# A change to a kernel

A Trainium2 kernel in raw Bass. Each change is traced through the code before it is run; then its result is given, and at the end why.

## The inputs

The reference program's inputs, by name, type and shape:

~~~text
L0_attn_inputs: float32 [2, 2048, 1024]
L0_attn_conv_w: float32 [3, 1024, 768]
L0_attn_conv_b: float32 [768]
L0_attn_wq: float32 [256, 16, 64]
L0_attn_bq: float32 [16, 64]
L0_attn_wk: float32 [256, 16, 64]
L0_attn_bk: float32 [16, 64]
L0_attn_wv: float32 [256, 16, 64]
L0_attn_bv: float32 [16, 64]
L0_attn_wo: float32 [16, 64, 256]
L0_attn_bo: float32 [256]
L0_attn_proj_w: float32 [256, 1024]
L0_attn_proj_b: float32 [1024]
L0_ffn_W_base: float32 [1024, 1024]
L0_ffn_b_base: float32 [1024]
L0_ffn_W_gate: float32 [8, 1024]
L0_ffn_W_thr: float32 [1, 1024]
L0_ffn_b_thr: float32 [1]
L0_ffn_A: float32 [8, 16, 1024]
L0_ffn_B: float32 [8, 1024, 16]
~~~

## The kernel

This version passes the check below. Parts that the changes do not touch are left out, as marked.

~~~python
import math
from collections import namedtuple
from contextlib import ExitStack
import numpy as np
import concourse.bass as bass
from concourse import mybir
F32 = mybir.dt.float32
F32R = mybir.dt.float32r
ALU = mybir.AluOpType
ACT = mybir.ActivationFunctionType
AX_X = mybir.AxisListType.X
P = 128
BATCH, SEQ, DM = 2, 2048, 1024
TOK = BATCH * SEQ
STAGES = 4
TAPS = 3
WB = 256
HEADS, DH = 16, 64
# ... lines 19 to 21 left out
ST = 512
NST = TOK // ST
ST_SEQ = SEQ // ST
BLK = ST // P
NBLK = TOK // P
CC = DM // P
CF = 3 * WB // P
KC = WB // P
HP = HEADS // 2
XS = 3
WCOLS = DM + ER + EXPERTS + 2
GATE0 = DM + ER
MAIN = 768
TAILW = WCOLS - MAIN
TAIL_PITCH = 512
TAIL_DM = DM - MAIN
BANKS = ((0, 384), (384, MAIN), (MAIN, WCOLS))
QUAD = 4
UT = 1024
UQ = UT // QUAD
NU = TOK // UT
CPG = 2
GRAN = CC // CPG
FP = CF // 2
# ... lines 46 to 59 left out
HI, LO = 0, 1
PASSES = ((HI, HI), (HI, LO), (LO, HI))
class AttentionStart:
    V, K, Q = (4, 6), (2, 4), (0, 2)
    WV, WK, WQ, WO = range(4)
    NW = KC * HE
    def __init__(self, ctx, nc):
        def sb(name, shape, dt):
            return ctx.enter_context(nc.sbuf_tensor(name, shape, dt))
        def sem(name):
            return ctx.enter_context(nc.semaphore(name))
        NW, TILE = self.NW, CF * ST
        self.banks = [ctx.enter_context(nc.psum_tensor(f"bank{chr(97 + i)}", [P, ST], F32)) for i in range(8)]
        self.arena = sb("weights", [P, ARENA], F32R)
        self.stages = sb("weight_stage", [P, 2 * WCOLS], F32)
        self.stage = self.stages[:, 0:NW]
        self.craw = sb("conv_tile", [P, CF, ST], F32)
        self.out = sb("features_out", [P, KC, ST], F32)
        self.mask = sb("causal_mask", [P, P], F32)
        self.ident = sb("identity", [P, P], F32)
        self.bq, self.bk = sb("q_bias", [P, HP], F32), sb("k_bias", [P, HP], F32)
# ... lines 81 to 83 left out
        self.cs = self.arena[:, 6 * NW:6 * NW + 2 * TILE].rearrange("p (i f n) -> p i f n", i=2, f=CF)
        self.bias_loaded = sem("attn_bias_loaded")
        self.wv_loaded, self.stage_loaded = sem("wv_loaded"), sem("weight_stage_loaded")
        self.w_hi, self.w_lo = sem("attn_w_hi"), sem("attn_w_lo")
        self.zeroed, self.masks = sem("attn_zeroed"), sem("attn_masks")
        self.c_loaded = sem("conv_tile_loaded")
        self.c_hi, self.c_lo = sem("conv_tile_hi"), sem("conv_tile_lo")
        self.stored = sem("stored")
        self.y_stored = [sem(f"conv_y_stored{i}") for i in range(2)]
        self.evac, self.fin_done = sem("conv_evacuated"), sem("conv_finished")
# ... lines 94 to 96 left out
    def at(self, name, shape, dt, offset):
        assert 0 <= offset and offset + 4 * math.prod(shape[1:]) <= 4 * SCRATCH, name
        return self.nc.alloc_sbuf_tensor_at(name, shape, dt, offset=self.base + offset)
def conv_phase(ctx, nc, xT, conv_w, conv_b, convT, attn, attn_w, q_bias, k_bias, v_bias, o_bias):
# ... lines 101 to 122 left out
    def sem(name):
        return ctx.enter_context(nc.semaphore(name))
# ... lines 125 to 136 left out
    bias = attn.at("conv_bias", [P, CF], F32, 80960)
# ... lines 138 to 155 left out
    w_hi, w_lo = sem("conv_w_hi"), sem("conv_w_lo")
# ... lines 157 to 170 left out
    evac, fin_done = attn.evac, attn.fin_done
    y_stored = attn.y_stored
    stored = attn.stored
    def sync(sp):
# ... lines 175 to 227 left out
        def load_first_tile():
# ... lines 229 to 231 left out
            for h in range(2):
                part = slice(h * CF // 2, (h + 1) * CF // 2)
# ... lines 234 to 301 left out
    def gpsimd(pool):
# ... lines 303 to 306 left out
        for r in range(QUAD):
            rows = mask4[:, r, :].rearrange("p (k n) -> p k n", k=QUAD)
# ... lines 309 to 313 left out
    def scalar(act):
# ... lines 315 to 333 left out
        def evacuate(u):
            s = u // NU
            for p in range(FP):
# ... lines 337 to 347 left out
                for f in range(2):
                    bank = acc[2 * p + f]
                    if s == 0:
                        last = nc.scalar.activation(dst[:, f], bank[:], ACT.Copy)
                    elif s == 1:
                        nc.scalar.activation(dst[:, f, 0, :], bank[:, 0, :], ACT.Identity, scale=-1.0 / 6.0,
                                             bias=bias[:, 2 * p + f:2 * p + f + 1])
# ... lines 355 to 400 left out
    def vector(dve):
# ... lines 402 to 408 left out
        def mix(j):
# ... lines 410 to 412 left out
            if s == 2:
                dve.wait_ge(t_loaded[j % 2], 16 * ((j - 2 * GRAN * NU) // 2 + 1))
                first = step(stt(t[:, 1], t[:, 2], -2.0, t[:, 0]), "x", x_step)
# ... lines 416 to 473 left out
        def finish_second(u, p, halves=(0, 1)):
# ... lines 475 to 571 left out
        attn.finish_conv = finish_second
    def tensor(pe):
# ... lines 574 to 586 left out
        for u in range(U):
            for g in range(GRAN):
# ... lines 589 to 592 left out
                if u % NU == 0 and g < GRAN - 1:
                    for c in chunks:
                        if j == 0:
                            pe.wait_ge(first_lo if c == 0 else x_lo, 1)
                        pe.wait_ge(first_w_lo if c == 0 and j == 0 else w_lo,
                                   1 if c == 0 and j == 0 else CC * (u // NU) + c + 1)
                        for f in range(CF):
                            if j == 0 and c == 0 and f == CF // 2:
                                pe.wait_ge(w_lo, 1)
# ... lines 602 to 604 left out
                else:
                    if u % NU == 0:
                        pe.wait_ge(w_lo, CC * (u // NU + 1))
# ... lines 608 to 615 left out
class FfnStart:
    LAST_TAILS = 2
    def __init__(self, ctx, nc, attn, proj_w, ffn_w, lora_b):
        def sem(name):
            return ctx.enter_context(nc.semaphore(name))
        def parts(a, n):
            return attn.arena[:, a:a + 2 * n].rearrange("p (i n) -> p i n", i=2)
        qk = attn.at("q_and_k", [P, 2, 2, ST], F32, 0)
        self.k, self.q = qk[:, 0, :, :], qk[:, 1, :, :]
        second, kept = attn.start[1], CC - self.LAST_TAILS
        spare = second + 2 * MAIN * CC
        near = (attn.start[attn.WO] - spare) // (2 * TAIL_PITCH)
        tails = [attn.arena[:, spare:spare + near * 2 * TAIL_PITCH].rearrange("p (k i n) -> p k i n", k=near, i=2),
                 attn.at("tail_weights", [P, kept - near, 2, TAIL_PITCH], F32R, 45376),
# ... lines 630 to 637 stand in the diff
        self.stage = [attn.stages[:, i * WCOLS:(i + 1) * WCOLS] for i in range(2)]
        self.stage += [attn.at(f"weight_stage{i}", [P, WCOLS], F32, a)[:] for i, a in ((2, 61760), (3, 66432))]
        f = [(ffn_w[k], ((self.wt[k], MAIN, WCOLS), (self.wf[k], 0, MAIN)), WCOLS) for k in range(CC)]
# ... lines 641 to 646 stand in the diff
        self.yr = raw[:, 2 * DM:2 * DM + 2 * KC * P].rearrange("p (i k n) -> p i k n", i=2, k=KC)
        self.ys = attn.at("y_split", [P, 2, 2, KC, P], F32R, 71488)
        self.pb = attn.at("proj_b_rows", [P, DM], F32, 75584)
        self.w_loaded = [sem(f"ffn_w_loaded{i}") for i in range(STAGES)]
        self.w_hi = sem("ffn_w_hi")
        self.w_lo = [sem(f"ffn_w_lo{n}") for n in range(len(self.weights))]
# ... lines 653 to 656 left out
        self.y_hi, self.y_lo = sem("y_hi"), sem("y_lo")
        self.attn_stored = attn.stored
        self.proj_done = sem("proj_done")
        self.res1_ready = sem("res1_ready")
# ... lines 661 to 666 left out
        self.ln_step = [sem(f"ln{k + 1}_step") for k in range(2)]
        self.var_ready = [sem(f"ln{k + 1}_var_ready") for k in range(2)]
        self.rstd_ready = [sem(f"ln{k + 1}_rstd_ready") for k in range(2)]
# ... lines 670 to 676 stand in the diff
            last = nc.scalar.activation(dst[:, HI, :], self.stage[n % STAGES][:, a:b], ACT.Copy, scale=scale)
        return last
    def split_low(self, eng, n):
        for dst, a, b in self.weights[n][1]:
            last = eng.tensor_tensor(dst[:, LO, :], self.stage[n % STAGES][:, a:b], dst[:, HI, :].bitcast(F32),
                                     ALU.subtract)
        return last
    def project_half(self, nc, i, par, h, bank):
        n = 0
        for kc in range(KC):
            for a, b in PASSES:
                mm = nc.tensor.matmul(bank[:], self.ys[:, par, a, kc, :], self.wp[kc][:, b, h * ST:(h + 1) * ST],
                                      start=(n == 0), stop=(n == 5))
                n += 1
        mm.then_inc(self.proj_done, 1)
    def add_half(self, nc, dve, i, par, h, bank, res):
        if h == 0:
            dve.wait_ge(self.xb_ready, i + 1)
        dve.wait_ge(self.proj_done, 2 * i + h + 1)
        cols = slice(h * ST, (h + 1) * ST)
        nc.vector.tensor_tensor(res[:, cols], bank[:], self.xt[:, par, cols], ALU.add).then_inc(self.res1_ready, 1)
    def ln_stats(self, nc, dve, i, k, src):
        step = self.ln_step[k]
        for h in range(2):
            nc.vector.bn_stats(self.stats[:, k, h, :], src[:, h * ST:(h + 1) * ST]).then_inc(step, 1)
        dve.wait_ge(step, self.LN_STEPS * i + 2)
        dve.sem_inc(self.stats_seen, 1)
        nc.vector.bn_aggr(self.mv[:, k, :], self.stats[:, k, :, :]).then_inc(step, 1)
    def ln_apply(self, nc, dve, i, k, src, dst, ready):
        dve.wait_ge(self.ln_step[k], self.LN_STEPS * i + 3)
        dve.wait_ge(self.rstd_ready[k], i + 1)
        nc.vector.tensor_scalar(dst, src, self.mv[:, k, 0:1], self.rstd[:, k:k + 1], ALU.subtract,
                                ALU.mult).then_inc(ready, 1)
# ... lines 710 to 715 left out
def attention_phase(ctx, nc, convT, attn, yT, ffn, x, y_blocks, proj_b):
    PAIRS = NST * HP
    def sem(name):
        return ctx.enter_context(nc.semaphore(name))
    w, cs, craw = attn.w, attn.cs, attn.craw
    mask, ident = attn.mask, attn.ident
    bq, bk, bv, bo = attn.bq, attn.bk, attn.bv, attn.bo
    v = attn.at("v_heads", [P, BLK, HE], F32, 8192)
    q, k = ffn.q, ffn.k
    probs = attn.at("scores_and_probs", [P, 2, 2 * BLK, P], F32, 24576)
    top = attn.at("score_max", [P, 2, 2 * BLK], F32, SCORE_SMALL)
    ntop = attn.at("score_neg_max", [P, 2, 2 * BLK], F32, SCORE_SMALL + 64)
# ... lines 728 to 739 stand in the diff
        return w[n][:, part, :].rearrange("p (k n) -> p k n", k=KC)[:, kc, cols]
    def wo(part, s, cols):
        return w[attn.WO][:, part, :].rearrange("p (k n) -> p k n", k=HP)[:, s, cols]
    w_hi, w_lo = attn.w_hi, attn.w_lo
    c_loaded, c_hi, c_lo = attn.c_loaded, attn.c_hi, attn.c_lo
    v_done, v_ready = sem("v_done"), sem("v_ready")
    qk_done = sem("qk_done")
    q_ready, k_ready = sem("q_ready"), sem("k_ready")
    s_done = sem("scores_done")
    scores_seen = sem("scores_seen")
    masked = sem("scores_masked")
    ntop_ready = sem("neg_max_ready")
    exps, inv_ready, normed = sem("exps"), sem("inv_sum_ready"), sem("probs_normed")
    t_done, t0_ready, t1_ready = sem("probsT_done"), sem("probsT0_ready"), sem("probsT1_ready")
# ... lines 754 to 761 stand in the diff
        return not isinstance(t, int) or 0 <= pair(t, s) < PAIRS
    def tiles(eng, tile):
        tile(0)
        with eng.Fori(1, NST - 1) as t:
            tile(t)
# ... lines 767 to 779 stand in the diff
        def load_conv(t):
            sp.wait_ge(c_lo, 3 * t)
            for h in range(2):
                part = slice(h * CF // 2, (h + 1) * CF // 2)
                sp.dma_start(craw[:, part, :], convT[t][:, part, :]).then_inc(c_loaded, 16)
        def store(t):
            sp.wait_ge(y_ready, KC * t + KC)
            sp.dma_start(yT[t], y).then_inc(stored, 16)
        for i in range(2):
            sp.wait_ge(attn.y_stored[i], 32 * NU * FP // 2)
        load_conv(1)
        with sp.Fori(1, NST - 1) as t:
            store(t - 1)
            load_conv(t + 1)
        sp.wait_ge(c_lo, 3 * NST)
        sp.wait_ge(stored, 16 * (MASK_STORES + 1))
        for i in range(2):
            sp.dma_start(ffn.yr[:, i, :, :], y_blocks[i]).then_inc(ffn.y_loaded[i], 16)
            sp.dma_start(ffn.xt[:, i, :], x[i]).then_inc(ffn.x_loaded[i], 16)
        sp.dma_start(ffn.pb[:], proj_b.partition_broadcast(P)).then_inc(ffn.pb_loaded, 16)
        for n, (src, _, cols) in enumerate(ffn.weights):
            if n == ffn.AFTER_V:
                store(NST - 2)
            if n >= STAGES:
                sp.wait_ge(ffn.w_lo[n - STAGES], 1)
            sp.dma_start(ffn.stage[n % STAGES][:, 0:cols], src).then_inc(ffn.w_loaded[n % STAGES], 16)
        store(NST - 1)
    def gpsimd(pool):
# ... lines 808 to 810 left out
        with pool.Fori(1, NST) as t:
            for n, (a, b) in ((0, V), (2, Q)):
                pool.wait_ge(c_hi, 3 * t + n + 1)
                pool.wait_ge(c_lo, 3 * t + n)
                nc.gpsimd.tensor_tensor(cs[:, LO, a:b, :], craw[:, a:b, :], cs[:, HI, a:b, :].bitcast(F32),
                                        ALU.subtract).then_inc(c_lo, 1)
        pool.wait_ge(ffn.pb_loaded, 16)
        for i in range(2):
            pool.wait_ge(ffn.x_loaded[i], 16)
            nc.gpsimd.tensor_tensor(ffn.xt[:, i, :], ffn.xt[:, i, :], ffn.pb[:], ALU.add).then_inc(ffn.xb_ready, 1)
        for n in POOL_SHARE:
            if n == AFTER_SCORES_SEEN:
                pool.wait_ge(ntop_ready, 2 * PAIRS)
            if n == ROOT_AHEAD:
                ffn.inverse_root(nc, pool, 0, 0)
            pool.wait_ge(ffn.w_hi, n + 1)
            ffn.split_low(nc.gpsimd, n).then_inc(ffn.w_lo[n], 1)
    def scalar(act):
# ... lines 829 to 840 stand in the diff
                for i in range(h * BLK, (h + 1) * BLK):
                    last = nc.scalar.activation(probs[:, s % 2, i, :], probs[:, s % 2, i, :], ACT.Exp,
# ... lines 843 to 854 stand in the diff
                act.wait_ge(y_done, KC * t + m + 1)
                nc.scalar.activation(y[:, m, :], ps_y[m][:], ACT.Identity, bias=bo[:, m:m + 1]).then_inc(y_ready, 1)
        def split_ffn(n):
            act.wait_ge(ffn.w_loaded[n % STAGES], 16 * (n // STAGES + 1))
            if n >= ffn.AFTER_V:
# ... lines 860 to 865 stand in the diff
        def split_y():
# ... lines 867 to 914 stand in the diff
        def split_k(t):
            a, b = K
            dve.wait_ge(c_hi, 3 * t + 2)
# ... lines 918 to 935 stand in the diff
                nc.vector.tensor_scalar(ntop[:, s % 2, half], top[:, s % 2, half], -SCORE_SCALE, None,
                                        ALU.mult).then_inc(ntop_ready, 1)
        def normalize(g, s):
            dve.wait_ge(exps, g + 1)
            nc.vector.reciprocal(inv[:, s % 2, :], total[:, s % 2, :]).then_inc(inv_ready, 1)
            dve.wait_ge(inv_ready, g + 1)
# ... lines 942 to 953 stand in the diff
            ffn.split_low(nc.vector, n).then_inc(ffn.w_lo[n], 1)
        def split_b():
            raw, hi, lo = ffn.stage[0][:, 0:DM], ffn.wb[:, HI, :].bitcast(F32), ffn.wb[:, LO, :]
            dve.wait_ge(ffn.w_hi, 1)
            nc.vector.scalar_tensor_tensor(out=lo, in0=raw, scalar=SCALING, in1=hi, op0=ALU.mult,
                                           op1=ALU.subtract).then_inc(ffn.w_lo[0], 1)
        def split_y():
            for i in range(2):
# ... lines 962 to 1023 stand in the diff
                    last = nc.tensor.matmul(bank[:], cs[:, a, V[0] + kc, b * P:(b + 1) * P], wqkv(attn.WV, c, kc, cols),
# ... lines 1025 to 1079 stand in the diff
            if s == 0 and not first:
                pe.wait_ge(y_ready, KC * t)
            for m in range(KC):
                for i, (a, c) in enumerate(PASSES):
                    last = nc.tensor.matmul(ps_y[m][:], wo(a, s, slice(m * P, (m + 1) * P)), oT[:, s % 2, c, :],
# ... lines 1085 to 1145 stand in the diff
        return ctx.enter_context(nc.semaphore(name))
    wp, wf, wt, wb = ffn.wp, ffn.wf, ffn.wt, ffn.wb
    pb, bb = ffn.pb, attn.at("base_b_rows", [P, DM], F32, 36928)
    bt = attn.at("thr_b", [P, 2], F32, 32768)
    ident = attn.ident
    xt, yr, ys = ffn.xt, ffn.yr, ffn.ys
# ... lines 1152 to 1171 left out
    xb_ready, y_hi, y_lo = ffn.xb_ready, ffn.y_hi, ffn.y_lo
    proj_done, res1_ready, x1_ready = ffn.proj_done, ffn.res1_ready, ffn.x1_ready
# ... lines 1174 to 1195 left out
    def sync(sp):
        def load(i, par):
            sp.wait_ge(res1_ready, 2 * i - 2)
            sp.dma_start(xt[:, par, :], x[i]).then_inc(x_loaded[par], 16)
            sp.wait_ge(y_lo, i - 1)
# ... lines 1201 to 1205 left out
            if not last(n, 3):
                load(i + 3, 1 - par)
            if n != 0:
                store(i - 1, 1 - par)
# ... lines 1210 to 1215 stand in the diff
        for par in range(2):
            sp.wait_ge(stored[par], 16 * (NBLK // 2))
    def gpsimd(pool):
        def add_proj_b(i, par):
            pool.wait_ge(x_loaded[par], 8 * (i - par) + 16)
            nc.gpsimd.tensor_tensor(xt[:, par, :], xt[:, par, :], pb[:], ALU.add).then_inc(xb_ready, 1)
        def add_base_b(i, par, reuse):
            pool.wait_ge(x1_ready, i + 1)
# ... lines 1224 to 1238 left out
        pool.wait_ge(ffn.w_hi, 10)
        ffn.split_low(nc.gpsimd, 9).then_inc(ffn.w_lo[9], 1)
        windows(pool, window)
        ffn.inverse_root(nc, pool, NBLK - 1, 1)
    def scalar(act):
        def split_y(i, par):
            act.wait_ge(y_loaded[par], 8 * (i - par) + 16)
            act.wait_ge(proj_done, 2 * (i - 1))
            nc.scalar.activation(ys[:, par, HI, :, :], yr[:, par, :, :], ACT.Copy).then_inc(y_hi, 1)
        def gate_exps(i):
# ... lines 1249 to 1251 left out
            nc.scalar.activation(den[:, 1:2], hg[:, ER + EXPERTS:ER + EXPERTS + 1], ACT.Exp, scale=-1.0,
                                 bias=bt[:, 1:2]).then_inc(ge_ready, 1)
        def split_hT(i, par):
            act.wait_ge(hT_done, i + 1)
            nc.scalar.activation(hT[:, HI, :], ps_f[par][0][:, HT0:HT0 + P], ACT.Copy).then_inc(hT_hi, 1)
# ... lines 1257 to 1273 left out
    def vector(dve):
        def first_norm(i, par, reuse, banks=ps_a, first=False):
# ... lines 1276 to 1301 left out
        def split_y(i, par):
            dve.wait_ge(y_hi, i + 1)
            nc.vector.tensor_tensor(ys[:, par, LO, :, :], yr[:, par, :, :], ys[:, par, HI, :, :].bitcast(F32),
                                    ALU.subtract).then_inc(y_lo, 1)
# ... lines 1306 to 1338 left out
        def split_xT(i, par):
            for h in range(2):
                dve.wait_ge(xT_hi, 2 * i + h + 1)
                part = slice(4 * h, 4 * h + 4)
# ... lines 1343 to 1361 left out
    def tensor(pe):
        def project(i, par, banks=ps_a):
            pe.wait_ge(y_lo, i + 1)
            if not (isinstance(i, int) and i < 2):
                pe.wait_ge(xT_lo, 2 * i)
            for h in range(2):
                ffn.project_half(nc, i, par, h, banks[h])
        def transpose_x1(i, par):
            pe.wait_ge(x1_ready, i + 1)
# ... lines 1371 to 1375 left out
        def base(i, par, n, kcs):
            a0, b0 = BANKS[n]
            for kc in kcs:
                if n == 2 and isinstance(i, int) and i == 0:
                    pe.wait_ge(ffn.w_lo[ffn.AFTER_QK + kc], 1)
                for k, (a, b) in enumerate(PASSES):
                    weight = wt[kc][:, b, :] if n == 2 else wf[kc][:, b, a0:b0]
# ... lines 1383 to 1391 left out
        def experts(i, par):
            pe.wait_ge(hT_lo, i + 1)
            for n, (a0, b0) in enumerate(BANKS):
                b0 = min(b0, DM)
                for k, (a, b) in enumerate(PASSES):
                    mm = nc.tensor.matmul(ps_f[par][n][:, 0:b0 - a0], hT[:, a, :], wb[:, b, a0:b0],
                                          start=False, stop=(k == 2), skip_group_check=True)
            mm.then_inc(base_done, 1)
        def window(i, par, n):
            pe.wait_ge(xT_lo, 2 * i + 2)
# ... lines 1402 to 1407 stand in the diff
            base(i, par, 1, range(CC // 2))
            transpose_h(i, par)
            base(i, par, 1, range(CC // 2, CC))
            if not last(n, 2):
# ... lines 1412 to 1419 stand in the diff
def build(nc, ins, out):
    convT = nc.dram_tensor("convT_scratch", [NST, P, CF, ST], F32).ap()
    yT = nc.dram_tensor("yT_scratch", [P, KC, TOK], F32).ap()
    with ExitStack() as ctx:
        attn = AttentionStart(ctx, nc)
        ffn = FfnStart(ctx, nc, attn, ins["proj_w"], ins["ffn_w"], ins["lora_b"])
        with ExitStack() as both:
            conv = conv_phase(both, nc, ins["xT"], ins["conv_w"], ins["conv_b"], convT, attn, ins["attn_w"],
                              ins["q_bias"], ins["k_bias"], ins["v_bias"], ins["o_bias"])
            attention = attention_phase(both, nc, convT, attn, TileColumns(yT, ST), ffn, ins["x"], TileColumns(yT, P),
# ... lines 1430 to 1505 left out
~~~

## The check

Each version is built for the chip and then run in the instruction-level simulator with its race detector on. The run must end, and the outputs must be finite and agree with the reference within bounds. A version can fail by a data race, a semaphore race, a deadlock, NaN or inf, wrong values, a read of memory that it has not written, or a refusal by the build. The simulator fills memory that was never written with NaN and refuses most reads of bytes that still belong to an earlier tile.

## Change 1, to the kernel above

~~~diff
--- before.py
+++ after.py
@@ -630,8 +630,9 @@
                  attn.at("last_tail_weights", [P, self.LAST_TAILS, 2, TAIL_PITCH], F32R, 320)]
         self.wp = [parts(attn.start[attn.WV] + 2 * DM * k, DM) for k in range(KC)]
         self.wf = [parts(second + 2 * MAIN * k, MAIN) for k in range(CC)]
-        self.wt = [tail[:, k, :, 0:TAILW] for tail, count in zip(tails, (near, kept - near, self.LAST_TAILS))
-                   for k in range(count)]
+        order = [(0, k) for k in range(near)] + [(1, k) for k in range(1, kept - near)] + [(1, 0)]
+        order += [(2, k) for k in range(self.LAST_TAILS)]
+        self.wt = [tails[n][:, k, :, 0:TAILW] for n, k in order]
         self.wb = parts(attn.start[attn.WO] + 2 * attn.NW, DM)
         wo = attn.start[attn.WO]
         self.x1T = attn.arena[:, wo:wo + 4 * DM].rearrange("p (i h k n) -> p i h k n", i=2, h=2, k=CC)
@@ -641,6 +642,7 @@
         p = [(proj_w[k], ((self.wp[k], 0, DM),), DM) for k in range(KC)]
         self.weights = [(lora_b, ((self.wb, 0, DM),), DM)] + p + f
         self.AFTER_V, self.AFTER_QK = 1, 1 + KC
+        self.AFTER_HEADS = self.AFTER_QK + kept - 1
         self.AFTER_SCORES = len(self.weights) - self.LAST_TAILS
         raw = attn.craw[:].rearrange("p f n -> p (f n)")
         self.xt = raw[:, 0:2 * DM].rearrange("p (i n) -> p i n", i=2)
@@ -670,7 +672,7 @@
         self.stats_seen = sem("ln_stats_seen")
         self.x1_ready = sem("x1_ready")
         self.first_x1 = attn.bv
-        self.banks_of_1 = attn.banks[6], attn.banks[5]
+        self.banks_of_1 = attn.banks[2], attn.banks[3]
     LN_STEPS = 3
     def split_high(self, nc, n, scale=1.0):
         for dst, a, b in self.weights[n][1]:
@@ -728,12 +730,15 @@
     total = attn.at("prob_sum", [P, 2, 2 * BLK], F32, SCORE_SMALL + 128)
     inv = attn.at("prob_inv_sum", [P, 2, 2 * BLK], F32, SCORE_SMALL + 192)
     oT = attn.at("heads_out", [P, 2, 2, ST], F32R, 36928)
-    probsT = attn.at("probs_T", [P, 2, ST], F32, 32768)
+    probsT = [attn.at(f"probs_T{i}", [P, 2, ST], F32, a) for i, a in enumerate((32768, 45376))]
     y = attn.out[:, 0:KC, :]
-    ps_qt, ps_kt = attn.banks[0], attn.banks[7]
-    ps_s = attn.banks[1:3]
-    ps_o, ps_v = attn.banks[3], attn.banks[6]
     ps_y = attn.banks[4:6]
+    ps_s = (attn.banks[0], attn.banks[1]), (attn.banks[2], attn.banks[3])
+    ps_k, ps_q = (attn.banks[0], attn.banks[2]), (attn.banks[1], attn.banks[3])
+    ps_t = (attn.banks[0], attn.banks[1]), (attn.banks[3], attn.banks[6])
+    ps_o, ps_v = attn.banks[6:8], (attn.banks[2], attn.banks[7])
+    FIRST_KQ = {0: (attn.banks[7], attn.banks[0]), 1: (attn.banks[7], attn.banks[0]), 2: attn.banks[4:6]}
+    FIRST_V = (attn.banks[6], attn.banks[6], attn.banks[6], attn.banks[7])
     def rows(j):
         return slice(j * DH, (j + 1) * DH)
     def wqkv(n, part, kc, cols):
@@ -754,8 +759,8 @@
     o_done, o_hi, o_lo = sem("heads_out_done"), sem("heads_out_hi"), sem("heads_out_lo")
     y_done, y_ready, stored = sem("attn_out_done"), sem("attn_out_ready"), attn.stored
     V, K, Q = attn.V, attn.K, attn.Q
-    V_SPLIT, QK_SPLIT = 4, 5
-    LAST_SUMS = (1, 2)
+    STEPS = HP // 2
+    LAST_STEP = STEPS - 1
     def pair(t, s):
         return HP * t + s
     def exists(t, s):
@@ -767,13 +772,9 @@
         tile(NST - 1)
     def is_last(t):
         return isinstance(t, int) and t == NST - 1
-    FFN_STEPS = ((0,), (), (), (1,), (2,), (4,), (), (6, 7))
-    FFN_AHEAD = {(HP - 3, "heads"): 3, (HP - 1, "probsT"): 5}
-    POOL_SHARE, AFTER_SCORES_SEEN, ROOT_AHEAD = range(1, 8), 4, 6
-    PROJECT_STEP = HP - 2
+    POOL_SHARE, AFTER_SCORES_SEEN, ROOT_AHEAD = range(1, 8), 4, 4
     ffn.y_ready, ffn.Y_COUNT = y_ready, KC * NST
-    first_res = probs[:, 0, :, :].rearrange("p n k -> p (n k)")
-    Y_STEP = 2
+    first_res = ffn.xt[:, 0, :]
     def v_group(t, s):
         return pair(t, s) + BLK, s % BLK, slice(ST, 2 * ST) if s < BLK else slice(0, ST)
     def sync(sp):
@@ -829,12 +830,12 @@
         def split(parts):
             for a, b in parts:
                 nc.scalar.activation(cs[:, HI, a:b, :], craw[:, a:b, :], ACT.Copy).then_inc(c_hi, 1)
-        def q_out(g, s):
+        def kq_out(g, s, first=False):
+            bank_k, bank_q = FIRST_KQ[g] if first else (ps_k[s % 2], ps_q[s % 2])
+            act.wait_ge(qk_done, 2 * g + 1)
+            nc.scalar.activation(k[:, s % 2, :], bank_k[:], ACT.Identity, bias=bk[:, s:s + 1]).then_inc(k_ready, 1)
             act.wait_ge(qk_done, 2 * g + 2)
-            nc.scalar.activation(q[:, s % 2, :], ps_qt[:], ACT.Identity, bias=bq[:, s:s + 1]).then_inc(q_ready, 1)
-        def k_out(g, s):
-            act.wait_ge(qk_done, 2 * g + 1)
-            nc.scalar.activation(k[:, s % 2, :], ps_kt[:], ACT.Identity, bias=bk[:, s:s + 1]).then_inc(k_ready, 1)
+            nc.scalar.activation(q[:, s % 2, :], bank_q[:], ACT.Identity, bias=bq[:, s:s + 1]).then_inc(q_ready, 1)
         def exp(g, s):
             for h in range(2):
                 act.wait_ge(ntop_ready, 2 * g + h + 1)
@@ -843,12 +844,12 @@
                                                 bias=ntop[:, s % 2, i:i + 1], scale=SCORE_SCALE,
                                                 accum_out=total[:, s % 2, i:i + 1])
             last.then_inc(exps, 1)
-        def probsT_out(g):
+        def probsT_out(g, s):
             act.wait_ge(t_done, 2 * g + 1)
-            nc.scalar.activation(probsT[:, 0, :], ps_qt[:], ACT.Copy).then_inc(t0_ready, 1)
+            nc.scalar.activation(probsT[s % 2][:, 0, :], ps_t[s % 2][0][:], ACT.Copy).then_inc(t0_ready, 1)
         def heads_out(g, s):
             act.wait_ge(o_done, g + 1)
-            nc.scalar.activation(oT[:, s % 2, HI, :], ps_o[:], ACT.Copy).then_inc(o_hi, 1)
+            nc.scalar.activation(oT[:, s % 2, HI, :], ps_o[s % 2][:], ACT.Copy).then_inc(o_hi, 1)
         def out(t):
             act.wait_ge(stored, 16 * (MASK_STORES + t))
             for m in range(KC):
@@ -860,6 +861,8 @@
                 act.wait_ge(v_done, PAIRS)
             if n >= ffn.AFTER_QK:
                 act.wait_ge(qk_done, 2 * PAIRS)
+            if n >= ffn.AFTER_HEADS:
+                act.wait_ge(o_done, PAIRS)
             if n >= ffn.AFTER_SCORES:
                 act.wait_ge(s_done, 2 * PAIRS)
             ffn.split_high(nc, n, SCALING if n == 0 else 1.0).then_inc(ffn.w_hi, 1)
@@ -867,48 +870,71 @@
             for i in range(2):
                 act.wait_ge(ffn.y_loaded[i], 16)
                 nc.scalar.activation(ffn.ys[:, i, HI, :, :], ffn.yr[:, i, :, :], ACT.Copy).then_inc(ffn.y_hi, 1)
+        def last_steps(t):
+            for m in (STEPS - 2, STEPS - 1):
+                a, s = pair(t, 2 * m), 2 * m
+                if m == STEPS - 2:
+                    probsT_out(a, s)
+                    probsT_out(a + 1, s + 1)
+                    split_ffn(3)
+                    exp(a + 2, s + 2)
+                    heads_out(a, s)
+                    heads_out(a + 1, s + 1)
+                    exp(a + 3, s + 3)
+                    split_ffn(4)
+                else:
+                    probsT_out(a, s)
+                    split_ffn(5)
+                    probsT_out(a + 1, s + 1)
+                    heads_out(a, s)
+                    heads_out(a + 1, s + 1)
+                    for n in (6, 7, 8):
+                        split_ffn(n)
         def tile(t):
-            for s in range(HP):
-                if s == V_SPLIT and exists(t, HP):
+            for m in range(STEPS):
+                a, s = pair(t, 2 * m), 2 * m
+                if is_last(t) and m == STEPS - 2:
+                    last_steps(t)
+                    return
+                probsT_out(a, s)
+                probsT_out(a + 1, s + 1)
+                if m == 0 and exists(t, -1):
+                    out(t - 1)
+                exp(a + 2, (s + 2) % HP)
+                if isinstance(t, int) and t == 0 and m == 0:
+                    act.wait_ge(attn.fin_done, 2 * NU * FP - 1)
+                heads_out(a, s)
+                heads_out(a + 1, s + 1)
+                if m == 1 and exists(t, HP):
                     act.wait_ge(c_loaded, 32 * (t + 2))
-                    act.wait_ge(v_done, pair(t, s) + BLK)
+                    act.wait_ge(v_done, pair(t, BLK) + BLK)
                     split([V])
-                if s == 2 and exists(t, -1):
-                    out(t - 1)
-                if exists(t, s + 2):
-                    k_out(pair(t, s + 2), (s + 2) % HP)
-                    q_out(pair(t, s + 2), (s + 2) % HP)
-                if s == QK_SPLIT and exists(t, HP):
+                if exists(t, s + 4):
+                    kq_out(a + 4, (s + 4) % HP)
+                exp(a + 3, (s + 3) % HP)
+                if exists(t, s + 4):
+                    kq_out(a + 5, (s + 5) % HP)
+                if m == 1 and exists(t, HP):
                     act.wait_ge(qk_done, 2 * pair(t, HP))
                     split([K, Q])
-                if isinstance(t, int) and t == 0 and s == 1:
-                    act.wait_ge(attn.fin_done, 2 * NU * FP - 1)
-                if is_last(t) and (s, "heads") in FFN_AHEAD:
-                    split_ffn(FFN_AHEAD[s, "heads"])
-                if exists(t, s - 1):
-                    heads_out(pair(t, s - 1), s - 1)
-                if is_last(t) and (s, "probsT") in FFN_AHEAD:
-                    split_ffn(FFN_AHEAD[s, "probsT"])
-                probsT_out(pair(t, s))
-                if exists(t, s + 1):
-                    exp(pair(t, s + 1), s + 1)
-                if isinstance(t, int) and t == 0 and s == HP - 1:
+                if isinstance(t, int) and t == 0 and m == LAST_STEP:
                     act.wait_ge(attn.fin_done, 2 * NU * FP)
-                if is_last(t):
-                    for n in FFN_STEPS[s]:
-                        split_ffn(n)
-                    if s == Y_STEP:
-                        split_y()
+                if is_last(t) and m == 0:
+                    split_ffn(0)
+                if is_last(t) and m == 1:
+                    split_ffn(1)
+                    split_ffn(2)
+                    split_y()
         act.wait_ge(attn.bias_loaded, 64)
-        for g in range(2):
-            k_out(g, g)
-            q_out(g, g)
+        kq_out(0, 0, True)
+        kq_out(1, 1, True)
+        exp(0, 0)
+        kq_out(2, 2, True)
+        exp(1, 1)
+        kq_out(3, 3)
         act.wait_ge(attn.stage_loaded, 48)
         nc.scalar.activation(w[attn.WO][:, HI, :], attn.stage, ACT.Copy).then_inc(w_hi, 1)
-        exp(0, 0)
         tiles(act, tile)
-        heads_out(PAIRS - 1, HP - 1)
-        split_ffn(8)
         out(NST - 1)
         ffn.split_rest = lambda: [split_ffn(n) for n in (9, 10)]
     def vector(dve):
@@ -918,18 +944,18 @@
             dve.wait_ge(c_lo, 3 * t + 1)
             nc.vector.tensor_tensor(cs[:, LO, a:b, :], craw[:, a:b, :], cs[:, HI, a:b, :].bitcast(F32),
                                     ALU.subtract).then_inc(c_lo, 1)
-        def v_out(n, b, cols, bank=ps_v):
+        def v_out(n, b, cols, bank):
             dve.wait_ge(v_done, n + 1)
             nc.vector.tensor_tensor(v[:, b, cols], bank[:], bv[:, cols], ALU.add).then_inc(v_ready, 1)
-        def mask_max(g, s, halves=(0, 1)):
-            for h in halves:
+        def mask_max(g, s):
+            for h in range(2):
                 dve.wait_ge(s_done, 2 * g + h + 1)
                 dve.sem_inc(scores_seen, 1)
                 half = slice(h * BLK, (h + 1) * BLK)
                 for n in range(BLK):
                     i = h * BLK + n
                     last = nc.vector.tensor_tensor_reduce(
-                        out=probs[:, s % 2, i, :], in0=ps_s[h][:, n * P:(n + 1) * P], in1=mask[:], scale=1.0,
+                        out=probs[:, s % 2, i, :], in0=ps_s[s % 2][h][:, n * P:(n + 1) * P], in1=mask[:], scale=1.0,
                         scalar=LOWEST, op0=ALU.add, op1=ALU.max, accum_out=top[:, s % 2, i:i + 1])
                 last.then_inc(masked, 1)
                 dve.wait_ge(masked, 2 * g + h + 1)
@@ -942,12 +968,12 @@
             nc.vector.tensor_tensor(probs[:, s % 2, :, :], probs[:, s % 2, :, :],
                                     inv[:, s % 2, :].unsqueeze(2).broadcast_to([P, 2 * BLK, P]),
                                     ALU.mult).then_inc(normed, 1)
-        def probsT_out(g):
+        def probsT_out(g, s):
             dve.wait_ge(t_done, 2 * g + 2)
-            nc.vector.tensor_copy(probsT[:, 1, :], ps_kt[:]).then_inc(t1_ready, 1)
+            nc.vector.tensor_copy(probsT[s % 2][:, 1, :], ps_t[s % 2][1][:]).then_inc(t1_ready, 1)
         def heads_out(g, s):
             dve.wait_ge(o_hi, g + 1)
-            nc.vector.tensor_tensor(oT[:, s % 2, LO, :], ps_o[:], oT[:, s % 2, HI, :].bitcast(F32),
+            nc.vector.tensor_tensor(oT[:, s % 2, LO, :], ps_o[s % 2][:], oT[:, s % 2, HI, :].bitcast(F32),
                                     ALU.subtract).then_inc(o_lo, 1)
         def split_ffn(n):
             dve.wait_ge(ffn.w_hi, n + 1)
@@ -962,62 +988,75 @@
                 dve.wait_ge(ffn.y_hi, i + 1)
                 nc.vector.tensor_tensor(ffn.ys[:, i, LO, :, :], ffn.yr[:, i, :, :],
                                         ffn.ys[:, i, HI, :, :].bitcast(F32), ALU.subtract).then_inc(ffn.y_lo, 1)
-        def last_pairs(t):
-            s = HP - 2
-            normalize(pair(t, s), s)
-            mask_max(pair(t, s + 1), s + 1, (0,))
-            probsT_out(pair(t, s))
-            heads_out(pair(t, s - 1), s - 1)
-            mask_max(pair(t, s + 1), s + 1, (1,))
-            ffn.add_half(nc, dve, 0, 0, 0, ps_v, first_res)
-            normalize(pair(t, s + 1), s + 1)
-            heads_out(pair(t, s), s)
-            ffn.add_half(nc, dve, 0, 0, 1, ps_v, first_res)
-            probsT_out(pair(t, s + 1))
+        def split_wo():
+            dve.wait_ge(w_hi, attn.WO + 1)
+            nc.vector.tensor_tensor(w[attn.WO][:, LO, :], attn.stage, w[attn.WO][:, HI, :].bitcast(F32),
+                                    ALU.subtract).then_inc(w_lo, 1)
+        def last_steps(t):
+            a, s = pair(t, HP - 4), HP - 4
+            probsT_out(a, s)
+            probsT_out(a + 1, s + 1)
+            mask_max(a + 2, s + 2)
+            mask_max(a + 3, s + 3)
+            heads_out(a, s)
+            heads_out(a + 1, s + 1)
+            ffn.add_half(nc, dve, 0, 0, 0, attn.banks[0], first_res)
+            ffn.add_half(nc, dve, 0, 0, 1, attn.banks[1], first_res)
+            normalize(a + 2, s + 2)
+            normalize(a + 3, s + 3)
+            probsT_out(a + 2, s + 2)
+            probsT_out(a + 3, s + 3)
+            ffn.ln_stats(nc, dve, 0, 0, first_res)
+            heads_out(a + 2, s + 2)
+            heads_out(a + 3, s + 3)
         def tile(t):
-            for s in range(HP):
-                if is_last(t) and s == HP - 2:
-                    last_pairs(t)
+            for m in range(STEPS):
+                a, s = pair(t, 2 * m), 2 * m
+                if is_last(t) and m == STEPS - 2:
+                    last_steps(t)
                     return
-                normalize(pair(t, s), s)
-                if isinstance(t, int) and t == 0 and s in LAST_SUMS:
-                    attn.finish_conv(3 * NU - 1, 2, (s - LAST_SUMS[0],))
-                if exists(t, s + 1):
-                    mask_max(pair(t, s + 1), s + 1)
-                if s == QK_SPLIT and exists(t, HP):
+                values = s < BLK or exists(t, HP)
+                zero = isinstance(t, int) and t == 0 and m == 0
+                probsT_out(a, s)
+                if values:
+                    v_out(*v_group(t, s), ps_v[0])
+                probsT_out(a + 1, s + 1)
+                if values:
+                    v_out(*v_group(t, s + 1), ps_v[1])
+                mask_max(a + 2, (s + 2) % HP)
+                mask_max(a + 3, (s + 3) % HP)
+                heads_out(a, s)
+                heads_out(a + 1, s + 1)
+                if zero:
+                    split_wo()
+                normalize(a + 2, (s + 2) % HP)
+                if zero:
+                    attn.finish_conv(3 * NU - 1, 2, (1,))
+                normalize(a + 3, (s + 3) % HP)
+                if m == 1 and exists(t, HP):
                     split_k(t + 1)
-                probsT_out(pair(t, s))
-                if s < BLK or exists(t, HP):
-                    v_out(*v_group(t, s))
-                if exists(t, s - 1):
-                    heads_out(pair(t, s - 1), s - 1)
-                if is_last(t):
-                    if s == 0:
-                        split_b()
-                    if s == Y_STEP:
-                        split_y()
+                if is_last(t) and m == 0:
+                    split_b()
+                if is_last(t) and m == 1:
+                    split_y()
         dve.wait_ge(attn.bias_loaded, 64)
-        v_out(0, 0, slice(0, ST))
+        v_out(0, 0, slice(0, ST), FIRST_V[0])
         attn.finish_conv(3 * NU - 1, 1)
-        v_out(1, 1, slice(0, ST))
+        v_out(1, 1, slice(0, ST), FIRST_V[1])
         dve.wait_ge(stored, 16 * MASK_STORES)
+        v_out(2, 2, slice(0, ST), FIRST_V[2])
         mask_max(0, 0)
-        v_out(2, 2, slice(0, ST))
-        v_out(3, 3, slice(0, ST), ps_o)
-        dve.wait_ge(w_hi, attn.WO + 1)
-        nc.vector.tensor_tensor(w[attn.WO][:, LO, :], attn.stage, w[attn.WO][:, HI, :].bitcast(F32),
-                                ALU.subtract).then_inc(w_lo, 1)
+        mask_max(1, 1)
+        v_out(3, 3, slice(0, ST), FIRST_V[3])
+        normalize(0, 0)
+        attn.finish_conv(3 * NU - 1, 2, (0,))
+        normalize(1, 1)
         tiles(dve, tile)
-        dve.wait_ge(ffn.res1_ready, 2)
-        ffn.ln_stats(nc, dve, 0, 0, first_res)
-        heads_out(PAIRS - 1, HP - 1)
         dve.wait_ge(v_ready, PAIRS)
         ffn.ln_apply(nc, dve, 0, 0, first_res, ffn.first_x1[:], ffn.x1_ready)
         split_ffn(8)
     def tensor(pe):
-        def project_v(n, b, cols, bank=ps_v):
-            if not (isinstance(n, int) and n == 0) and bank is ps_v:
-                pe.wait_ge(v_ready, n)
+        def project_v(n, b, cols, bank):
             i = 0
             for kc in range(KC):
                 for a, c in PASSES:
@@ -1025,55 +1064,46 @@
                                             start=(i == 0), stop=(i == 5))
                     i += 1
             last.then_inc(v_done, 1)
-        def project_qk(g, s, copied=None, count=0, t=None, ready=None):
-            for n, (weight, part, out) in enumerate(((attn.WK, K, ps_kt), (attn.WQ, Q, ps_qt))):
-                if copied is not None:
-                    pe.wait_ge(copied[n], count)
+        def project(weight, part, out, s):
+            i = 0
+            for kc in range(KC):
+                for a, c in PASSES:
+                    last = nc.tensor.matmul(out[:], wqkv(weight, a, kc, slice(s * P, (s + 1) * P)),
+                                            cs[:, c, part[0] + kc, :], start=(i == 0), stop=(i == 5))
+                    i += 1
+            last.then_inc(qk_done, 1)
+        def project_qk(g, s, t=None):
+            for n, (weight, part, out) in enumerate(((attn.WK, K, ps_k[s % 2]), (attn.WQ, Q, ps_q[s % 2]))):
+                pe.wait_ge(masked, 2 * (g - 2) + n + 1)
                 if t is not None:
                     pe.wait_ge(c_lo, 3 * t + n + 2)
-                if ready is not None and n == 1:
-                    pe.wait_ge(*ready)
-                    pe.wait_ge(c_lo, 3)
-                    pe.wait_ge(attn.evac, FP * (3 * NU - 1) + 1)
-                i = 0
-                for kc in range(KC):
-                    for a, c in PASSES:
-                        last = nc.tensor.matmul(out[:], wqkv(weight, a, kc, slice(s * P, (s + 1) * P)),
-                                                cs[:, c, part[0] + kc, :], start=(i == 0), stop=(i == 5))
-                        i += 1
-                last.then_inc(qk_done, 1)
-        def make_scores(g, s, first):
+                project(weight, part, out, s)
+        def make_scores(g, s):
             pe.wait_ge(q_ready, g + 1)
             pe.wait_ge(k_ready, g + 1)
-            if not first:
-                pe.wait_ge(masked, 2 * g)
             for b in range(BLK):
                 cols = slice(b * P, (b + 1) * P)
                 for j in range(2):
-                    last = nc.tensor.matmul(ps_s[j][:, cols], q[rows(j), s % 2, cols], k[rows(j), s % 2, cols],
+                    last = nc.tensor.matmul(ps_s[s % 2][j][:, cols], q[rows(j), s % 2, cols], k[rows(j), s % 2, cols],
                                             start=True, stop=True)
                     if b == BLK - 1:
                         last.then_inc(s_done, 1)
-        def transpose_probs(g, s, projected):
+        def transpose_probs(g, s):
             pe.wait_ge(normed, g + 1)
-            pe.wait_ge(q_ready, projected)
-            pe.wait_ge(k_ready, projected)
-            for j, out in enumerate((ps_qt, ps_kt)):
+            for j, out in enumerate(ps_t[s % 2]):
                 for b in range(BLK):
                     last = nc.tensor.transpose(out[:, b * P:(b + 1) * P], probs[:, s % 2, j * BLK + b, :], ident[:])
                 last.then_inc(t_done, 1)
-        def weigh_v(g, s, groups, first):
+        def weigh_v(g, s, groups):
             pe.wait_ge(t0_ready, g + 1)
             pe.wait_ge(t1_ready, g + 1)
             pe.wait_ge(v_ready, groups)
-            if not first:
-                pe.wait_ge(o_lo, g)
             for b in range(BLK):
                 cols = slice(b * P, (b + 1) * P)
                 for j in range(2):
                     head = slice((2 * s + j) * DH, (2 * s + j + 1) * DH)
-                    last = nc.tensor.matmul(ps_o[j * DH:(j + 1) * DH, cols], v[:, b, head], probsT[:, j, cols],
-                                            start=True, stop=True)
+                    last = nc.tensor.matmul(ps_o[s % 2][j * DH:(j + 1) * DH, cols], v[:, b, head],
+                                            probsT[s % 2][:, j, cols], start=True, stop=True)
             last.then_inc(o_done, 1)
         def add_out(t, g, s, first):
             pe.wait_ge(o_lo, g + 1)
@@ -1085,61 +1115,110 @@
                                             start=(s == 0 and i == 0), stop=(s == HP - 1 and i == 2))
                 if s == HP - 1:
                     last.then_inc(y_done, 1)
-        def project_first(h):
-            if h == 0:
-                pe.wait_ge(ffn.y_lo, 1)
-                for n in range(ffn.AFTER_V, ffn.AFTER_QK):
-                    pe.wait_ge(ffn.w_lo[n], 1)
-                pe.wait_ge(v_ready, PAIRS)
+        def project_block(i, h, bank):
+            ffn.project_half(nc, i, i, h, bank)
+        def transposes_and_values(t, m, zero):
+            a, s = pair(t, 2 * m), 2 * m
+            values = s < BLK or exists(t, HP)
+            if exists(t, s + 2):
+                pe.wait_ge(k_ready, a + 3)
+                pe.wait_ge(q_ready, a + 3)
+            transpose_probs(a, s)
+            if values:
+                pe.wait_ge(k_ready, a + 4)
+                if s == BLK:
+                    pe.wait_ge(c_lo, 3 * (t + 1) + 1)
+                project_v(*v_group(t, s), ps_v[0])
+            if exists(t, s + 2):
+                pe.wait_ge(q_ready, a + 4)
+            if zero:
+                pe.wait_ge(v_ready, BLK)
             else:
-                pe.wait_ge(ffn.res1_ready, 1)
-            ffn.project_half(nc, 0, 0, h, ps_v)
+                pe.wait_ge(o_lo, a)
+            transpose_probs(a + 1, s + 1)
+            if values:
+                project_v(*v_group(t, s + 1), ps_v[1])
+        def scores_and_heads(t, m):
+            a, s = pair(t, 2 * m), 2 * m
+            values = s < BLK or exists(t, HP)
+            pe.wait_ge(t0_ready, a + 1)
+            pe.wait_ge(t1_ready, a + 1)
+            make_scores(a + 2, (s + 2) % HP)
+            if values:
+                pe.wait_ge(v_ready, a + BLK + 1)
+            pe.wait_ge(t0_ready, a + 2)
+            make_scores(a + 3, (s + 3) % HP)
+            pe.wait_ge(t1_ready, a + 2)
+            groups = pair(t, BLK) if s < BLK else pair(t, 2 * BLK)
+            weigh_v(a, s, groups)
+            if values:
+                pe.wait_ge(v_ready, a + BLK + 2)
+            weigh_v(a + 1, s + 1, groups)
         def tile(t):
-            zero = isinstance(t, int) and t == 0
-            for s in range(HP):
-                g = pair(t, s)
-                if exists(t, s + 2):
-                    project_qk(g + 2, (s + 2) % HP, (k_ready, q_ready) if zero and s == 0 else (t1_ready, t0_ready),
-                               2 if zero and s == 0 else g, t + 1 if s + 2 == HP else None)
-                if exists(t, s + 1):
-                    make_scores(g + 1, s + 1, False)
-                if exists(t, s - 1):
-                    weigh_v(g - 1, (s - 1) % HP, pair(t, BLK) if 1 <= s <= BLK else
-                            pair(t, 2 * BLK) if s else pair(t, 0), zero and s == 1)
-                if is_last(t) and s == HP - 1:
-                    add_out(t, g - 2, s - 2, False)
-                if is_last(t) and s >= PROJECT_STEP:
-                    project_first(s - PROJECT_STEP)
-                transpose_probs(g, s, g + 3 if exists(t, s + 2) else PAIRS)
-                if s < BLK or exists(t, HP):
-                    if s == BLK:
-                        pe.wait_ge(c_lo, 3 * (t + 1) + 1)
-                    project_v(*v_group(t, s))
-                if zero and s == 2:
+            for m in range(STEPS):
+                a, s = pair(t, 2 * m), 2 * m
+                zero = isinstance(t, int) and t == 0
+                if is_last(t) and m == STEPS - 1:
+                    return
+                transposes_and_values(t, m, zero and m == 0)
+                scores_and_heads(t, m)
+                if exists(t, s + 4):
+                    for i in range(2):
+                        project_qk(a + 4 + i, (s + 4 + i) % HP, t + 1 if s + 4 == HP and i == 0 else None)
+                if is_last(t) and m == STEPS - 2:
+                    pe.wait_ge(ffn.y_lo, 1)
+                    for n in range(ffn.AFTER_V, ffn.AFTER_QK):
+                        pe.wait_ge(ffn.w_lo[n], 1)
+                    for h in range(2):
+                        pe.wait_ge(masked, 2 * (a + 2) + h + 1)
+                        project_block(0, h, attn.banks[h])
+                if zero and m == 0:
                     pe.wait_ge(w_lo, attn.WO + 1)
-                if is_last(t) and s == HP - 1:
-                    add_out(t, g - 1, s - 1, False)
-                elif exists(t, s - 2):
-                    add_out(t if s >= 2 else t - 1, g - 2, (s - 2) % HP, zero)
+                add_out(t, a, s, zero)
+                add_out(t, a + 1, s + 1, zero)
+        def last_step(t):
+            a, s = pair(t, HP - 2), HP - 2
+            pe.wait_ge(ffn.y_lo, 2)
+            pe.wait_ge(masked, 2 * PAIRS)
+            project_block(1, 0, ffn.banks_of_1[0])
+            pe.wait_ge(ffn.res1_ready, 2)
+            transpose_probs(a, s)
+            pe.wait_ge(o_lo, a)
+            transpose_probs(a + 1, s + 1)
+            weigh_v(a, s, PAIRS)
+            pe.wait_ge(t1_ready, a + 2)
+            weigh_v(a + 1, s + 1, PAIRS)
+            add_out(t, a, s, False)
+            add_out(t, a + 1, s + 1, False)
         pe.wait_ge(w_lo, attn.WV + 1)
         pe.wait_ge(c_lo, 1)
-        project_v(0, 0, slice(0, ST))
+        project_v(0, 0, slice(0, ST), FIRST_V[0])
         pe.wait_ge(w_lo, attn.WK + 1)
         pe.wait_ge(c_lo, 2)
-        project_qk(0, 0, ready=(w_lo, attn.WQ + 1))
-        project_v(1, 1, slice(0, ST))
-        project_qk(1, 1, (k_ready, q_ready), 1)
+        project(attn.WK, K, FIRST_KQ[0][0], 0)
+        pe.wait_ge(w_lo, attn.WQ + 1)
+        pe.wait_ge(c_lo, 3)
+        pe.wait_ge(attn.evac, FP * (3 * NU - 1) + 1)
+        project(attn.WQ, Q, FIRST_KQ[0][1], 0)
+        pe.wait_ge(v_ready, 1)
+        project_v(1, 1, slice(0, ST), FIRST_V[1])
+        pe.wait_ge(k_ready, 1)
+        project(attn.WK, K, FIRST_KQ[1][0], 1)
+        pe.wait_ge(q_ready, 1)
+        project(attn.WQ, Q, FIRST_KQ[1][1], 1)
+        pe.wait_ge(v_ready, 2)
+        project_v(2, 2, slice(0, ST), FIRST_V[2])
         pe.wait_ge(attn.evac, FP * 3 * NU)
-        make_scores(0, 0, True)
-        project_v(2, 2, slice(0, ST))
-        project_v(3, 3, slice(0, ST), ps_o)
+        pe.wait_ge(q_ready, 2)
+        make_scores(0, 0)
+        make_scores(1, 1)
+        project_v(3, 3, slice(0, ST), FIRST_V[3])
+        project(attn.WK, K, FIRST_KQ[2][0], 2)
+        project(attn.WQ, Q, FIRST_KQ[2][1], 2)
+        project_qk(3, 3)
         pe.wait_ge(attn.masks, MASK_STORES + 1)
         tiles(pe, tile)
-        weigh_v(PAIRS - 1, HP - 1, pair(NST, 0), False)
-        pe.wait_ge(ffn.y_lo, 2)
-        pe.wait_ge(ffn.res1_ready, 2)
-        ffn.project_half(nc, 1, 1, 0, ffn.banks_of_1[0])
-        add_out(NST - 1, PAIRS - 1, HP - 1, False)
+        last_step(NST - 1)
     return Phase(sync, gpsimd, scalar, vector, tensor)
 def ffn_phase(ctx, nc, x, yT, attn, ffn, b_base, b_thr, out):
     def sem(name):
@@ -1210,6 +1289,7 @@
         for b, src in ((bb[:], b_base), (bt[:, 0:1], b_thr)):
             sp.dma_start(b, src.partition_broadcast(P)).then_inc(bias_loaded, 16)
         sp.wait_ge(ffn.attn_stored, 16 * (MASK_STORES + NST))
+        sp.wait_ge(x1_ready, 1)
         load(2, 0)
         windows(sp, window)
         store(NBLK - 1, 1)
@@ -1402,6 +1482,8 @@
             if n is None or n >= 2:
                 pe.wait_ge(res2_ready, 3 * (i - 1))
             base(i, par, 2, range(CC))
+            if n == 0:
+                pe.wait_ge(res1_ready, 4)
             base(i, par, 0, range(CC))
             if not last(n, 1):
                 transpose_x1(i + 1, 1 - par)
@@ -1412,8 +1494,8 @@
                 project(i + 2, par)
             experts(i, par)
         transpose_x1(0, 0)
+        ffn.project_half(nc, 1, 1, 1, ffn.banks_of_1[1])
         pe.wait_ge(ffn.y_ready, ffn.Y_COUNT)
-        ffn.project_half(nc, 1, 1, 1, ffn.banks_of_1[1])
         pe.wait_ge(ffn.w_lo[0], 1)
         windows(pe, window)
     return Phase(sync, gpsimd, scalar, vector, tensor)
~~~

### Trace

1. Hunks in the diff's order.
- `self.wt`: `order` moves slot 0 of "tail_weights" (offset 45376) to last of the kept tails.
- `AFTER_HEADS` is new.
- `banks_of_1` goes from banks 6, 5 to 2, 3.
- `probsT` becomes two buffers, 32768 and 45376.
- PSUM map: `ps_s` (0,1),(2,3); `ps_k` 0,2; `ps_q` 1,3; `ps_t` (0,1),(3,6); `ps_o` 6,7; `ps_v` 2,7; `ps_y` 4,5; plus `FIRST_KQ` and `FIRST_V`.
- `first_res` moves to `ffn.xt[:, 0, :]`; `ROOT_AHEAD` is 4.
- The scalar, vector and tensor programs handle two pairs per step, with `last_steps` and `last_step` for the end.
- FFN phase: sync waits for `x1_ready`; PE waits for `res1_ready` 4 when n == 0; `project_half(1,1,1)` moves ahead of the `y_ready` wait.

2. Space at 45376. One `probsT` buffer is 2·512·4 = 4096 bytes, ending at 49472, which is exactly tail slot 0. `oT` ends at 36928+8192 = 45120, and the four small score arrays start at `SCORE_SMALL`. "tail_weights" runs to 61760, so it has 4 slots, near = 2 and kept = 6. The reordered slot is `wt[5]`, weight n = 3+5 = 8, and AFTER_HEADS = 3+6−1 = 8. `act.wait_ge(o_done, PAIRS)` therefore holds that write until every `weigh_v` has read `probsT`. Whether conv still uses these bytes at t = 0 is in left-out lines.

3. PE prologue. V0 is in bank 6, K0 in 7, and Q0 in 0 after `evac` 34. V1 in bank 6 comes after `v_ready` 1; K1 in 7 after `k_ready` 1; Q1 in 0 after `q_ready` 1; V2 in 6 after `v_ready` 2. After `evac` 36 and `q_ready` 2, scores 0 take banks 0,1 and scores 1 take 2,3. V3 takes bank 7; `make_scores(1, 1)` has already waited `k_ready` 2, so K1 is out of it. K2 and Q2 go to 4,5, and `project_qk(3, 3)` waits `masked` 3 and 4 for banks 2 and 3. ACT's k/q slot 0 is rewritten by `kq_out(2, 2, True)` after `exp(0, 0)`, which implies scores 0 are complete. Ordered.

4. A step with t = 0, m = 0 (a = 0).
Transposes of pair 0 into banks 0,1: Q1 and scores 0 are gone, since `normed` 1 follows masking. K2 and Q2 in 4,5 are copied out by `k_ready`, `q_ready` 3, before `add_out` writes there.
V4 into bank 2 waits `k_ready` 4. Transposes of pair 1 into 3 and 6 wait `q_ready` 4 and `v_ready` 4. V5 into bank 7 is covered by `v_ready` 4.
Scores 2 into banks 0,1 wait `t0_ready`, `t1_ready` 1. Scores 3 into 2,3 wait `v_ready` 5 and `t0_ready` 2.
Then `pe.wait_ge(t1_ready, a + 2)`, that is 2, precedes `weigh_v(0, ...)` into bank 6: pair 1's second transpose has been copied from bank 6 first. `v_ready` 6 precedes `weigh_v(1, ...)` into bank 7.

5. A middle step, t = 1, m = 2 (a = 12, s = 4). Transposes of 12 wait `k_ready` and `q_ready` 15. V16 waits `k_ready` 16 and the next tile's `c_lo`. Transposes of 13 wait `q_ready` 16 and `o_lo` 12, so pairs 10 and 11 are out of banks 6 and 7. `t1_ready` 14 again comes before `weigh_v(12)`. This step is sound for the same lines.

6. Last tile, m = 2 (PAIRS = 64, a = 60). `transposes_and_values` has no values; scores 62 and 63 follow with the same `t0_ready` and `t1_ready` waits. Block 0 goes to banks 0,1 after `masked` 125 and 126. It also needs `w_lo[1]`, `w_lo[2]` and `y_lo` 1. ACT's high splits 1 and 2 come at the end of m = 1, and Pool does lows 1 and 2 before its root. No cycle shows. Pool's root at n = 4 needs `ln_stats`, which DVE reaches after `probsT_out` of pair 63. ACT's split 8 needs `w_lo[4]` only after its own copies for 62 and 63, so that chain also ends.

7. `last_step`, a = 62, s = 6. Block 1's half 0 enters bank 2 after `masked` 128. `res1_ready` 2 frees banks 0,1. `transpose_probs(62, 6)` writes banks 0,1. `pe.wait_ge(o_lo, a)` is 62, so pairs 60 and 61 have left banks 6 and 7. `transpose_probs(a + 1, s + 1)` for pair 63, s = 7, uses `ps_t[1]`: banks 3 and 6. Bank 6 now holds the second head's transposed probabilities of pair 63.
Next is `weigh_v(a, s, PAIRS)`, with `ps_o[s % 2]` = `ps_o[0]` = bank 6. What holds it until bank 6 has been read?

8. The reader is DVE: `nc.vector.tensor_copy(probsT[s % 2][:, 1, :], ps_t[s % 2][1][:]).then_inc(t1_ready, 1)` with s = 7, which raises `t1_ready` to 64. The waits inside `weigh_v(62)` are `t0_ready` 63, `t1_ready` 63 and `v_ready` 64.
`t1_ready` 63 is pair 62's copy out of bank 1. `t0_ready` 63 is ACT's copy from bank 0. `v_ready` 64 was reached in this tile's second step, because values are made only for s < 4.
The line `pe.wait_ge(t1_ready, a + 2)` stands after `weigh_v(62)`, where `weigh_v(63)` would wait for the same value anyway. In step 4 it stands before.

9. Does another chain order them? DVE runs `probsT_out(a + 2, s + 2)` and then `probsT_out(a + 3, s + 3)`, which are pairs 62 and 63. The first raises `t1_ready` to 63 and PE may then go; the second waits only `t_done` 128, from the pair 63 transposes. Between the copy from bank 6 and the matmuls of `weigh_v(62)` there is no wait in either direction. PE in fact receives 63 just as DVE starts the copy of bank 6. The matmuls write partitions 0 to 127 of that bank with `start=True`. The PSUM page of the Trainium skill says two engines in one bank and quadrant at once raise a collision and are not arbitrated. So TensorE writes and a VectorE read of the same bytes are unordered.

10. Remaining places, briefly. Pair 63's `weigh_v` goes to bank 7, free since `o_lo` 62. `first_res` in `xt[:, 0, :]` is added in place at equal addresses; `sp.wait_ge(x1_ready, 1)` holds `load(2, 0)` until `ln_apply` has read it. Block 1's half 1 goes to bank 3 in the FFN phase, after `weigh_v(63)` has waited `t0_ready` 64, so bank 3 has been copied. The bank lists `ps_a` and `ps_f` are left out. Operands stay legal: no Pool access to PSUM is added.

11. Weighing. The prologue, ordinary steps, tail slot and residual move close on printed waits. The last step does not: `weigh_v(62)` overwrites bank 6 while DVE's copy of pair 63 from it is still unordered. The missing order holds on every schedule, so the race detector should report it. Wrong values would only be the consequence. The forecast is a data race on PSUM bank 6 near the end of the attention phase.

Verdict before the run: it fails with a data race (chance of passing: 4 in 100).

### Result

The version failed with a data race.

~~~text
PsumBankConflict: PSUM bank conflict (core 0): DVE READ(bankg) and the earlier PE WRITE(bankg) both use PSUM bank 6, partitions 0-31, and nothing orders them: the earlier instruction is PE instruction #6525 and engine DVE is only synchronized with PE instructions through #6518.
Prior Instruction I-9479 :  PE Matmult out=[dt.float32@bankg_set+384:[[512, 64], [1, 128]]] in=[dt.float32@probs_T0_73_set+384:[[1024, 128], [1, 128]], dt.float32@v_heads_66_set+3840:[[4096, 128], [1, 64]]] start_tensor_calc=True stop_tensor_calc=True tile_size=(128, 64) tile_position=(0, 0) 
Current Instruction I-3625 : DVE TensorCopy wait:S[probsT_done]>=128 out=[dt.float32@probs_T1_74_set+512:[[1024, 128], [1, 512]]] in=[dt.float32@bankg_set:[[512, 128], [1, 512]]]  update:S[probsT1_ready]++1
~~~

## Trying a fix

Steps 7 to 9 found this: the DVE TensorCopy waiting `probsT_done` 128 is pair 63's copy from bank 6, and PE #6525 is a `weigh_v(62)` matmul. `weigh_v(a, s, PAIRS)` needs `t1_ready` 64 ahead of it, as `scores_and_heads` already arranges.

~~~diff
--- before.py
+++ after.py
@@ -1186,6 +1186,6 @@
             pe.wait_ge(o_lo, a)
             transpose_probs(a + 1, s + 1)
+            pe.wait_ge(t1_ready, a + 2)
             weigh_v(a, s, PAIRS)
-            pe.wait_ge(t1_ready, a + 2)
             weigh_v(a + 1, s + 1, PAIRS)
             add_out(t, a, s, False)
~~~

The copy that raises `t1_ready` to 64 now precedes every `weigh_v(62)` write to bank 6. No cycle arises: both transposes are issued before the wait, and DVE runs both `probsT_out` calls before `ln_stats` and `heads_out`. No count or space changes. The remaining risk is a second fault in the FFN phase, where the bank lists are left out and the first message may have hidden it; a pass is likely. Chance of passing: 88 in 100.

The patched version passed the check.

The pass confirms that the moved wait cures the fault: the copy from bank 6 now ends before the bank is rewritten, with no order beyond that; the patched version was not run on a chip. The forecast's "before `ln_stats` and `heads_out`" holds for pairs 62 and 63; `heads_out` of 60 and 61 runs earlier. No printed line shows another place to mend.

## Why change 1 failed

A wait orders a write after a read only when an increment that it needs comes from that read or is ordered after it; here no wait of that kind stood before pair 62's heads were written, and `t1_ready` 64 is one. The rule comes from the waits in the code, and the run bears it out. Before the change no such wait was needed: `ps_o` was bank 3, while the transposes used banks 0 and 7. A run on a chip could go wrong too: by the PSUM page of the Trainium skill colliding accesses are not arbitrated.

The trace in hindsight. The forecast was right. Steps 7 to 9 decided it and hold. Step 9's "just as DVE starts the copy" is a timing guess that the message does not show; the missing order does not depend on it. Step 2 rests on the values of `SCORE_SMALL` and `attn.start`, which are not printed, and step 6's Pool chain on `inverse_root`, which is left out. The patched version moves only this wait and passes, so the simulator reported nothing for the doubts of steps 2, 6 and 10; a pass settles nothing about the chip.

To carry over. When a change lets one PSUM bank serve two roles, check in every copy of the step, the special last one included, that a wait for the reader's completion, or for something ordered after it, stands before the next role's first write, not after it.
